# A change to a kernel

A Trainium2 kernel in raw Bass. Each change is traced through the code before it is run; then its result is given, and at the end why.

## The inputs

From the reference program:

~~~python
kernel_name = 'mk_prb_d2_jaxref_r8_2c4117'
~~~

The reference program's inputs, by name, type and shape:

~~~text
L0_attn_x: float32 [2, 1024, 128]
L0_attn_in_proj_w: float32 [512, 128]
L0_attn_conv_w: float32 [256, 1, 4]
L0_attn_conv_b: float32 [256]
L0_attn_A_log: float32 [256, 64]
L0_attn_B_w: float32 [64, 256]
L0_attn_C_w: float32 [64, 256]
L0_attn_D_param: float32 [256]
L0_attn_dt_w: float32 [256, 256]
L0_attn_dt_b: float32 [256]
L0_attn_out_proj_w: float32 [128, 256]
L0_attn_norm_w: float32 [128]
L0_ffn_router_gate: float32 [8, 128]
L0_ffn_w_gate: float32 [8, 512, 128]
L0_ffn_router_up: float32 [8, 128]
L0_ffn_w_up: float32 [8, 512, 128]
L0_ffn_router_down: float32 [8, 512]
L0_ffn_w_down: float32 [8, 128, 512]
L1_attn_Wq: float32 [16, 128, 64]
L1_attn_Wk: float32 [16, 128, 64]
L1_attn_Wv: float32 [16, 128, 64]
L1_attn_Wo: float32 [1024, 128]
L1_attn_gamma: float32 [128]
L1_attn_beta: float32 [128]
L1_ffn_w_up: float32 [512, 128]
L1_ffn_w_down: float32 [128, 512]
~~~

## The kernel

This version passes the check below. Parts that the changes do not touch are left out, as marked.

~~~python
import numpy as np
import concourse.bass as bass
from concourse import mybir
from collections import namedtuple
# ... lines 5 to 10 stand in the diff
AX = mybir.AxisListType
P = 128
B, S, D = 2, 1024, 128
T = B * S
NT = T // P
BLK = 512
INNER, STATE, KW = 256, 64, 4
DH = INNER // P
E, FF = 8, 512
KC = FF // P
H, HS = 16, 64
HP = H // 2
QT = S // P
EPS_LN, EPS_RMS, EPS_LN2, EPS_T = 1e-5, 1e-6, 1e-3, 1e-8
UN = 16
UNITS = STATE // UN
# ... lines 27 to 30 left out
VECS = V_A + DH * STATE
class Memory:
    pass
def prepare(nc, d, m, ps):
    with ExitStack() as ctx:
        sb = lambda n, s, t=FP32: ctx.enter_context(nc.sbuf_tensor(n, s, t))
        sem = lambda n: ctx.enter_context(nc.semaphore(n))
# ... lines 38 to 40 left out
        XP = m.u_mem[:, :].rearrange("p (a s) -> p a s", s=KW - 1 + S)
        bc_p = [XR[:, 8 * i:8 * i + 8, :].rearrange("p a h -> p (a h)").bitcast(BF16) for i in range(2)] + \
               [X[:, 0:8, :].rearrange("p a h -> p (a h)").bitcast(BF16)]
        xc = sb("xc", [P, DH, T])
        sz = sb("sz", [P, DH, T])
# ... lines 46 to 70 left out
        ld_x, ld_w, ld_e, ld_s, ld_c = sem("ld_x"), sem("ld_w"), sem("ld_e"), sem("ld_s"), sem("ld_c")
        consts = sem("p_consts")
        rr_in, rr_sqrt = sem("rr_in"), sem("rr_sqrt")
        v = sem("p_dve")
        a = sem("p_act")
        ln_done, xn_T, tok_T = sem("ln_done"), sem("xn_T"), sem("tok_T")
        zx_mm, zx_out, xc_done = sem("zx_mm"), sem("zx_out"), sem("xc_done")
        cv_ready, mm_dt, mm_bc, sp_abs, sp_exp, sp_relu, sp_ln, dt_done, u_done = [sem(n) for n in (
            "cv_ready", "mm_dt", "mm_bc", "sp_abs", "sp_exp", "sp_relu", "sp_ln", "dt_done", "u_done")]
        bc_hi, bc_done, rt_mm, rt_dif, rt_exp, cb_done, cb_T, cb_cp, cb_out, pt_out, lg = [sem(n) for n in (
# ... lines 81 to 84 left out
        batch_of = lambda x, b: x[:, :, b * S:(b + 1) * S]
        block = ctx.enter_context(nc.Block())
        @block.sync
        def _(sp):
# ... lines 89 to 104 left out
            sp.dma_start(m.xc_dram, xc[:, :, :]).then_inc(cb_out, 16)
            sp.wait_ge(zx_out, 16)
            sp.dma_start(m.sz_dram, sz[:, :, :]).then_inc(cb_out, 16)
            for b in range(B):
                sp.wait_ge(bc_done, 2 * b + 2)
                for q in range(2):
                    for part in range(3):
                        for ic in range(UNITS):
                            r0 = q * STATE + ic * UN
                            o0 = q * 48 + part * UN
                            k0 = 2 * UNITS * b + ic
                            sp.dma_start(m.PT[o0:o0 + UN, k0:k0 + UNITS + 1:UNITS, :],
                                         bc_p[part][r0:r0 + UN, b * S:(b + 1) * S].rearrange("p (k t) -> p k t", t=BLK)).then_inc(pt_out, 16)
            sp.wait_ge(cb_cp, 1)
            sp.dma_start(m.comb_dram[0:NT].rearrange("(g t) e n -> (t e) g n", g=2), cT[:, :, :]).then_inc(cb_out, 16)
            sp.dma_start(m.comb_dram[NT], cT[0:2 * E, 0, :]).then_inc(cb_out, 16)
            sp.wait_ge(pt_out, 16 * 6 * UNITS * B)
            sp.wait_ge(cb_out, 64)
            sp.wait_ge(ld_e, 96)
        @block.gpsimd
        def _(pool):
            nc.gpsimd.memset(XP[:, :, 0:KW - 1], 0.0).then_inc(consts, 1)
            nc.gpsimd.memset(m.zeros[:, :], 0.0)
# ... lines 128 to 134 stand in the diff
        def _(act):
            act.wait_ge(ld_s, 16)
            A_log = vec[:, V_A:V_A + DH * STATE].rearrange("p (c n) -> p c n", c=DH)
            nc.scalar.activation(m.A[:, :, :], A_log, ACT.Exp).then_inc(a, 1)
            act.wait_ge(a, 1)
            nc.scalar.mul(m.A[:, :, :], m.A[:, :, :], -1.0).then_inc(a, 1)
            act.wait_ge(rr_in, 1)
            nc.scalar.activation(rr[:, :, :], rr[:, :, :], ACT.Sqrt).then_inc(rr_sqrt, 1)
            for n, (blk, c) in enumerate(chunks):
                act.wait_ge(zx_mm, n + 1)
                if c < 2:
                    b, t0 = blk // 2, (blk % 2) * BLK
                    nc.scalar.copy(XP[:, c * B + b, KW - 1 + t0:KW - 1 + t0 + BLK], ps[4 + n % 4][:, :]).then_inc(zx_out, 1)
                else:
                    nc.scalar.activation(sz[:, c - 2, blk * BLK:(blk + 1) * BLK], ps[4 + n % 4][:, :], ACT.Silu).then_inc(zx_out, 1)
            def silu_xc(b):
                for c in range(DH):
                    i = b * DH + c
                    act.wait_ge(cv_ready, i + 1)
                    nc.scalar.activation(xc[:, c, b * S:(b + 1) * S], cv[i], ACT.Silu).then_inc(xc_done, 1)
            def high_parts(b):
                for blk in (2 * b, 2 * b + 1):
                    act.wait_ge(mm_bc, blk + 1)
                    nc.scalar.copy(bc_p[0][:, blk * BLK:(blk + 1) * BLK], ps[blk % 2][:, :]).then_inc(bc_hi, 1)
# ... lines 159 to 170 left out
            for b in range(B):
                act.wait_ge(sp_abs, 4 * b + 4)
                nc.scalar.activation(batch_of(m.dt, b), batch_of(m.dt, b), ACT.Exp, scale=-1.0).then_inc(sp_exp, 1)
            for b in range(B):
                act.wait_ge(sp_exp, b + 1)
                nc.scalar.activation(batch_of(m.dt, b), batch_of(m.dt, b), ACT.Ln, bias=m.one[:, 0:1]).then_inc(sp_ln, 1)
        @block.vector
        def _(dve):
# ... lines 179 to 194 left out
            link(nc.vector.tensor_tensor(rr[:, 1, :], rr[:, 1, :], mv[:, :, 1], ALU.mult))
# ... lines 196 to 198 left out
            for t in range(NT):
                ins = nc.vector.tensor_scalar(xn[:, t, :], X[:, t, :], mv[:, t, 0:1], rstd[:, t:t + 1], ALU.subtract, ALU.mult)
            link(ins)
            for t in range(NT):
                nc.vector.tensor_scalar(XR[:, t, :], xn[:, t, :], rms[:, t:t + 1], None, ALU.mult).then_inc(ln_done, 1)
            dve.wait_ge(ld_s, 16)
            nc.vector.tensor_copy(m.Dp[:, :], vec[:, V_D:V_D + DH])
            for q in range(4):
# ... lines 207 to 209 left out
                nc.vector.tensor_scalar(xrT[:, q * BLK:(q + 1) * BLK], ps[5 + 2 * (q % 2)][:, :], norm_w[:, 0:1], None, ALU.mult).then_inc(tok_T, 1)
# ... lines 211 to 214 left out
            for i in range(B * DH):
                b, c = i // DH, i % DH
                row = c * B + b
# ... lines 218 to 220 left out
                link(nc.vector.tensor_scalar(cv[i], XP[:, row, 0:S], conv_w[:, c, 0:1], conv_b[:, c:c + 1], ALU.mult, ALU.add))
                for k in range(1, KW):
                    ins = nc.vector.scalar_tensor_tensor(cv[i], XP[:, row, k:k + S], conv_w[:, c, k:k + 1], cv[i], ALU.mult, ALU.add)
# ... lines 224 to 226 left out
            def split(blk):
                c0 = slice(blk * BLK, (blk + 1) * BLK)
                dve.wait_ge(bc_hi, blk + 1)
                link(nc.vector.tensor_tensor(res[:, blk % 2, :], ps[blk % 2][:, :], bc_p[0][:, c0], ALU.subtract))
                link(nc.vector.tensor_copy(bc_p[1][:, c0], res[:, blk % 2, :]))
                nc.vector.tensor_tensor(bc_p[2][:, c0], res[:, blk % 2, :], bc_p[1][:, c0], ALU.subtract).then_inc(bc_done, 1)
# ... lines 233 to 235 left out
                if i % 4 == 0:
                    dve.wait_ge(xc_done, 3 + b)
                nc.vector.tensor_scalar(rl[b][:, i % 2, (i // 2 % 2) * BLK:(i // 2 % 2 + 1) * BLK], ps[dt_bank[i]][:, :],
                                        dt_b[:, i % 2:i % 2 + 1], 0.0, ALU.add, ALU.max).then_inc(sp_relu, 1)
            dve.wait_ge(rt_mm, 1)
            link(nc.vector.tensor_copy(L[:, :, :].rearrange("p a e -> p (a e)"), ps[3][:, 0:NT * 2 * E]))
            for r in range(NT * 2):
                ins = nc.vector.max(top[:, r, :], L[:, r, :])
            link(ins)
            nc.vector.tensor_tensor(dif[:, :], top[:, :, 1], top[:, :, 0], ALU.subtract).then_inc(rt_dif, 1)
            split(0)
            split(1)
            for r in range(NT * 2):
# ... lines 249 to 254 stand in the diff
            link(ins)
            dve.wait_ge(rt_exp, 1)
            link(nc.vector.tensor_scalar(pr[:, :, 0], dif[:, :], 1.0, None, ALU.add))
            link(nc.vector.reciprocal(pr[:, :, 0], pr[:, :, 0]))
            link(nc.vector.tensor_tensor(pr[:, :, 1], pr[:, :, 0], dif[:, :], ALU.mult))
            for j in range(2):
                link(nc.vector.tensor_tensor(oh[:, j, :, :], oh[:, j, :, :], pr[:, :, j:j + 1].to_broadcast([P, NT * 2, E]), ALU.mult))
# ... lines 262 to 269 stand in the diff
                relu(i)
            for b in range(B):
                dve.wait_ge(sp_relu, 4 * b + 4)
                dve.wait_ge(sp_ln, b + 1)
# ... lines 274 to 280 stand in the diff
            for q in range(4):
                pe.wait_ge(ln_done, 4 * q + 4)
                for k, src in enumerate((xn, XR)):
                    if q >= 2:
                        pe.wait_ge(tok_T, 2 * (q - 2) + k + 1)
                    for j in range(4):
                        ins = nc.tensor.transpose(ps[4 + 2 * (q % 2) + k][:, j * P:(j + 1) * P], src[:, 4 * q + j, :], m.ident[:, :])
                    ins.then_inc(xn_T, 1)
            pe.wait_ge(ld_w, 80)
            pe.wait_ge(tok_T, 8)
            for n, (blk, c) in enumerate(chunks):
                if n >= 4:
                    pe.wait_ge(zx_out, n - 3)
# ... lines 294 to 299 left out
            def product(bank, w, blk):
                for k in range(DH):
                    ins = nc.tensor.matmul(ps[bank][:, :], lhsT=w(k), rhs=xc[:, k, blk * BLK:(blk + 1) * BLK], start=(k == 0), stop=(k == DH - 1))
                return ins
            for b in range(B):
# ... lines 305 to 309 left out
                pe.wait_ge(zx_out, 16)
                for i in range(4 * b, 4 * b + 4):
                    if i in (5, 6):
                        pe.wait_ge(bc_done, i - 2)
                    if i == 7:
                        pe.wait_ge(cb_done, 1)
                        for g in range(2):
                            ins = nc.tensor.transpose(ps[3][:, g * P:(g + 1) * P],
                                                      oh[:, 0, :, :].rearrange("p a e -> p (a e)")[:, g * P:(g + 1) * P], m.ident[:, :])
                        ins.then_inc(cb_T, 1)
                        pe.wait_ge(cb_cp, 1)
                    product(dt_bank[i], lambda k: w_dtT[:, k, (i % 2) * P:(i % 2 + 1) * P], i // 2).then_inc(mm_dt, 1)
def scan_and_experts(nc, d, m, ps):
# ... lines 323 to 330 stand in the diff
        hh = dBx
        hC = sb("hC", [P, RH, DH, BLK])
        carry = sb("carry", [P, STATE, DH])
        cbb, xs, yb = m.cbb, m.xs, m.yb
        act_mem = sb("gate_act", [P, 2, FF])
        sg, gg = act_mem[:, 0, :], act_mem[:, 1, :]
        eo = act_mem[:, :, :].rearrange("p a n -> p (a n)")
        inter = sb("inter", [P, FF])
        interT = sb("interT", [P, KC, P])
        Ld = sb("Ld", [P, E])
        top = sb("topd", [P, E])
        idx = sb("idxd", [P, E], U32)
        idf = sb("idfd", [P, 2])
# ... lines 344 to 348 left out
        s_psB, s_Bs, s_dA, s_dBx, s_psC, s_scan, s_hC, s_y, s_carry = [sem(n) for n in (
            "psB_full", "Bs_full", "dA_full", "dBx_full", "psC_full", "scanned", "hC_full", "y_added", "carried")]
        s_cbb, s_xs, s_gate, s_up, s_tanh, s_gg, s_int, s_intT, s_intE, s_lg, s_lgc, s_dif, s_exp, s_dn0, s_dn1, s_cd, s_cmb, s_sum, s_out, s_q = [
            sem(n) for n in ("cbb_full", "xs_full", "gate_done", "up_done", "tanh_done", "gg_done",
                             "inter_done", "interT_mm", "interT_done", "logits_mm", "logits_out", "dif_done", "exp_done", "down0", "down1",
                             "weights_done", "weighted", "summed", "tile_out", "dve_own")]
        s_zero, s_yst, s_at, s_yout, s_init, s_back = sem("carry_zero"), sem("y_stored"), sem("reached"), sem("y_out"), sem("first_set"), sem("loaded_back")
        OFF = 4
        block = ctx.enter_context(nc.Block())
        def loops(eng, body, start_block, end_block):
            with eng.Fori(0, B, 1) as b:
                cb = b * (2 * STATE)
                with eng.Fori(0, 2, 1) as tc:
                    ct = tc * STATE
                    start_block(cb, ct)
                    with eng.Fori(0, UNITS, 1) as ic:
# ... lines 365 to 368 left out
        def _(sp):
# ... lines 370 to 376 left out
            def end_block(cb, ct):
                blk = (cb + ct) // STATE
# ... lines 379 to 381 left out
            sp.wait_ge(s_yst, 16 * (2 * B + 1))
        @block.scalar
        def _(act):
            act.sem_inc(s_Bs, OFF)
            act.sem_inc(s_dA, OFF)
            def copy_B(N, s):
                act.wait_ge(s_psB, N + (s + 1))
                act.wait_ge(s_dBx, N + (OFF + s - RB + 1))
                nc.scalar.copy(Bs[:, s % RB, :], psB[s % 2][:, :]).then_inc(s_Bs, 1)
            def turned(q):
                act.wait_ge(s_intT, q + 1)
                nc.scalar.copy(interT[:, :, :].rearrange("p k n -> p (k n)"), G[:, :]).then_inc(s_intE, 1)
# ... lines 394 to 396 left out
            def weigh(q, half):
# ... lines 398 to 400 left out
                for j in range(4):
                    e = 4 * half + j
                    ins = nc.scalar.mul(eo[:, e * P:(e + 1) * P], (U, G)[half][:, j * P:(j + 1) * P], cd[:, 0, e:e + 1])
                ins.then_inc(s_cmb, 1)
            def body(cb, ct, n0):
                N = cb + ct + n0
                t0 = (cb + ct) * 8
                q = N // UN
                for s in range(UN):
                    copy_B(N, s)
                    act.wait_ge(s_scan, N + (OFF + s - RA + 1))
                    nc.scalar.activation(dA[:, s % RA, 0, :], m.dt[:, 0, bass.ds(t0, BLK)], ACT.Exp, scale=m.A[:, 0, bass.ds(n0 + s, 1)])
                    nc.scalar.activation(dA[:, s % RA, 1, :], m.dt[:, 1, bass.ds(t0, BLK)], ACT.Exp, scale=m.A[:, 1, bass.ds(n0 + s, 1)]).then_inc(s_dA, 1)
                    if s == 2:
                        turned(q)
                    if s == 5:
                        exp_dif(q)
                    if s == 7:
                        weigh(q, 1)
                    if s == 8:
                        weigh(q, 0)
                    if s == 13:
                        act.wait_ge(s_gate, q + 2)
# ... lines 424 to 430 stand in the diff
            weigh(NT, 0)
        @block.gpsimd
        def _(pool):
            nc.gpsimd.memset(inter[:, :], 0.0).then_inc(s_int, 1)
            nc.gpsimd.memset(m.accx[:, 0, :], 0.0).then_inc(s_init, 1)
            pool.wait_ge(s_init, 1)
            pool.sem_inc(s_dBx, OFF)
            def add_up(q, sq):
                pool.wait_ge(s_cmb, 2 * q + 2)
                n = E * P
                for step in range(3):
                    n //= 2
                    if step:
# ... lines 444 to 446 left out
                pool.sem_inc(s_at, 1)
                a = m.accx[:, bass.ds(q, 1), :].rearrange("p a h -> p (a h)") if not isinstance(q, int) else m.accx[:, q, :]
                nc.gpsimd.tensor_tensor(a, a, eo[:, 0:P], ALU.add).then_inc(s_out, 1)
            def body(cb, ct, n0):
                N = cb + ct + n0
                t0 = (cb + ct) * 8
                q = N // UN
                for s in range(UN):
                    pool.wait_ge(s_Bs, N + (OFF + s + 1))
                    pool.wait_ge(s_hC, N + (OFF + s - RD + 1))
                    pool.sem_inc(s_at, 1)
                    nc.gpsimd.tensor_tensor(dBx[:, s % RD, :, :], m.u[:, :, bass.ds(t0, BLK)],
                                            Bs[:, s % RB, :].unsqueeze(1).to_broadcast([P, DH, BLK]), ALU.mult).then_inc(s_dBx, 1)
                    if s in (3, 6):
# ... lines 461 to 463 left out
                        pool.sem_inc(s_at, 1)
                        nc.gpsimd.tensor_tensor(xs[:, gu * E:(gu + 1) * E, :], cbb[:, gu * E:(gu + 1) * E, :],
                                                m.xnT[:, bass.ds(N * 8, P)].unsqueeze(1).to_broadcast([P, E, P]), ALU.mult).then_inc(s_xs, 1)
# ... lines 467 to 472 left out
            pool.wait_ge(s_yst, 16 * (2 * B))
# ... lines 474 to 481 left out
        def _(dve):
            dve.sem_inc(s_scan, OFF)
            dve.sem_inc(s_hC, OFF)
            dve.sem_inc(s_yst, 16)
            OWN = 7
            def link(ins):
                ins.then_inc(s_q, 1)
            def router(q, step):
                own = q * OWN
# ... lines 491 to 497 left out
                if step == 2:
                    dve.wait_ge(s_q, own + 1)
                    nc.vector.tensor_tensor(dif[:, :], top[:, 1:2], top[:, 0:1], ALU.subtract).then_inc(s_dif, 1)
                    link(nc.vector.max_index(idx[:, :], top[:, :], Ld[:, :]))
                if step == 3:
                    dve.wait_ge(s_q, own + 2)
# ... lines 504 to 507 left out
                if step == 5:
                    dve.wait_ge(s_q, own + 4)
                    link(nc.vector.reciprocal(pr[:, 0:1], pr[:, 0:1]))
                    dve.wait_ge(s_q, own + 5)
                    link(nc.vector.tensor_tensor(pr[:, 1:2], pr[:, 0:1], edif[:, :], ALU.mult))
                if step == 6:
                    nc.vector.tensor_scalar(cd[:, 0, :], m.iota8[:, :], idf[:, 0:1], pr[:, 0:1], ALU.is_equal, ALU.mult)
                    dve.wait_ge(s_q, own + 6)
                    link(nc.vector.tensor_scalar(cd[:, 1, :], m.iota8[:, :], idf[:, 1:2], pr[:, 1:2], ALU.is_equal, ALU.mult))
                if step == 7:
                    dve.wait_ge(s_q, own + 7)
                    nc.vector.tensor_tensor(cd[:, 0, :], cd[:, 0, :], cd[:, 1, :], ALU.add).then_inc(s_cd, 1)
            def times_C(N, s):
                dve.wait_ge(s_psC, N + (s + 1))
                dve.wait_ge(s_y, N + (OFF + s - RH + 1))
                nc.vector.tensor_tensor(hC[:, s % RH, :, :], hh[:, s % RD, :, :],
                                        psC[s % 2][:, :].unsqueeze(1).to_broadcast([P, DH, BLK]), ALU.mult).then_inc(s_hC, 1)
            def body(cb, ct, n0):
                N = cb + ct + n0
                q = N // UN
                for s in range(UN):
                    dve.wait_ge(s_dA, N + (OFF + s + 1))
                    dve.wait_ge(s_dBx, N + (OFF + s + 1))
                    for h in range(DH):
                        ins = nc.vector.tensor_tensor_scan(hh[:, s % RD, h, :], dA[:, s % RA, h, :], dBx[:, s % RD, h, :],
                                                           carry[:, bass.ds(n0 + s, 1), h], ALU.mult, ALU.add)
# ... lines 534 to 540 left out
                    if s == 12:
                        dve.wait_ge(s_tanh, q + 1)
                        nc.vector.scalar_tensor_tensor(gg, sg, 1.0, G[:, :], ALU.add, ALU.mult).then_inc(s_gg, 1)
                    if s == 15:
                        dve.wait_ge(s_gg, q + 1)
                        dve.wait_ge(s_up, q + 2)
                        nc.vector.scalar_tensor_tensor(inter[:, :], gg, 0.5, U[:, :], ALU.mult, ALU.mult).then_inc(s_int, 1)
                    dve.wait_ge(s_scan, N + (OFF + s + 1))
                    nc.vector.tensor_scalar(carry[:, bass.ds(n0 + s, 1), :].rearrange("p n h -> p (n h)"), hh[:, s % RD, :, BLK - 1],
                                            1.0, None, ALU.mult).then_inc(s_carry, 1)
                times_C(N, UN - 1)
            with dve.Fori(0, B, 1) as b:
                cb = b * (2 * STATE)
                nc.vector.memset(carry[:, :, :], 0.0).then_inc(s_zero, 1)
                with dve.Fori(0, 2, 1) as tc:
                    ct = tc * STATE
                    dve.wait_ge(s_zero, b + 1)
                    dve.wait_ge(s_carry, cb + ct)
                    dve.sem_inc(s_at, 1)
                    with dve.Fori(0, UNITS, 1) as ic:
                        body(cb, ct, ic * UN)
                    blk = (cb + ct) // STATE
                    dve.wait_ge(s_y, cb + ct + (OFF + STATE))
# ... lines 564 to 570 left out
        def _(pe):
            pe.sem_inc(s_y, OFF)
            pe.sem_inc(s_gate, 1)
            pe.sem_inc(s_up, 1)
# ... lines 575 to 581 left out
            def bcast_B(N, q, s):
                if s >= 2 or not isinstance(N, int):
# ... lines 584 to 588 left out
            def add_y(N, s):
                pe.wait_ge(s_hC, N + (OFF + s + 1))
                for t in range(4):
                    for h in range(DH):
                        j = t * DH + h
                        ins = nc.tensor.matmul(psY[j // 4][:, (j % 4) * P:(j % 4 + 1) * P], lhsT=hC[:, s % RH, h, t * P:(t + 1) * P],
                                               rhs=m.ident[:, :], is_transpose=True, start=False, stop=False, skip_group_check=True)
# ... lines 596 to 615 left out
            def body(cb, ct, n0):
                N = cb + ct + n0
                q = N // UN
                for s in range(UN):
                    bcast_B(N, q, s + AHEAD)
# ... lines 621 to 634 left out
            def start_block(cb, ct):
                for j in range(2):
                    nc.tensor.matmul(psY[j][:, :], lhsT=m.zeros[:, 0:P], rhs=m.zeros[:, :], start=True, stop=False, skip_group_check=True)
            def end_block(cb, ct):
                pe.wait_ge(s_yout, (cb + ct) // STATE + 1)
            for s in range(AHEAD):
# ... lines 641 to 646 left out
def gate_project_norm(nc, d, m, ps):
    with ExitStack() as ctx:
        sb = lambda n, s, t=FP32: ctx.enter_context(nc.sbuf_tensor(n, s, t))
        sem = lambda n: ctx.enter_context(nc.semaphore(n))
        yg = sb("yg", [P, 2, DH, BLK])
        st6, mv, r1 = sb("n_st6", [P, NT, 6]), sb("n_mv", [P, NT, 2]), sb("n_r", [P, NT])
        y_T, y_dx, y_gated, y_mm, y_acc = [sem(n) for n in ("y_T", "y_dx", "y_gated", "y_mm", "y_acc")]
        n_st, n_in, n_sqrt, n_rec, n_done, n_mm, n_cp = [sem(n) for n in ("n_stats", "n_in", "n_sqrt", "n_rec", "n_done", "n_mm", "n_cp")]
        y, xc, sz = m.y_back, m.xc_back, m.sz_back
        NB4, PER = T // BLK, BLK // P
# ... lines 657 to 688 left out
        def _(pool):
            for k in range(NB4 + 2):
                if k < NB4:
                    for h in range(DH):
                        pool.wait_ge(y_dx, 2 * k + h + 1)
                        nc.gpsimd.tensor_tensor(yg[:, k % 2, h, :], yg[:, k % 2, h, :], sz[:, h, k * BLK:(k + 1) * BLK], ALU.mult).then_inc(y_gated, 1)
        @block.scalar
        def _(act):
            for k in range(NB4):
                c = slice(PER * k, PER * (k + 1))
# ... lines 699 to 701 left out
                nc.scalar.copy(tiles(m.yatt, k), tiles(m.xn2, k))
                act.wait_ge(n_mm, k + 1)
                nc.scalar.copy(m.xn2T[:, k * BLK:(k + 1) * BLK], ps[6 + k % 2][:, :]).then_inc(n_cp, 1)
        @block.vector
        def _(dve):
            for i in range(NB4 + 1):
                if i < NB4:
                    for h in range(DH):
# ... lines 710 to 712 left out
                        nc.vector.scalar_tensor_tensor(yg[:, i % 2, h, :], xc[:, h, i * BLK:(i + 1) * BLK], m.Dp[:, h:h + 1],
                                                       ps[2 * (i % 2) + h][:, :], ALU.mult, ALU.add).then_inc(y_dx, 1)
                if i >= 1:
                    k = i - 1
                    c = slice(PER * k, PER * (k + 1))
# ... lines 718 to 732 left out
                    for t in range(PER * k, PER * (k + 1)):
                        ins = nc.vector.tensor_scalar(m.xn2[:, t, :], m.acc[:, t, :], mv[:, t, 0:1], r1[:, t:t + 1], ALU.subtract, ALU.mult)
                    ins.then_inc(n_done, 1)
def attention(nc, d, m, psum):
# ... lines 737 to 739 left out
    for b in range(B):
        mine = [("s", b, qt, h) for qt in ORDER for h in range(2)]
        for at, w in ((3, 0), (7, 1), (11, 2)):
            mine.insert(at + w, ("p", 1 - b, w, 0))
        entries += mine
    items = [e for e in entries if e[0] == "s"]
    NE, NI, NP = len(entries), len(items), len(items) // 2
    entry_of = [i for i, e in enumerate(entries) if e[0] == "s"]
    last_w = max(i for i, e in enumerate(entries) if e[0] == "p" and e[1] == 1)
    PRO = 3
    LT, LV, LP = 2, 4, 3
    entry = lambda k: entry_of[k % NI] + (k // NI) * NE
    with ExitStack() as ctx:
        sb = lambda n, s, t=FP32: ctx.enter_context(nc.sbuf_tensor(n, s, t))
        sem = lambda n: ctx.enter_context(nc.semaphore(n))
        wqkv = sb("wqkv", [P, 3, P])
# ... lines 756 to 763 stand in the diff
        nmax = sb("nmax", [P, 2])
        rsum = sb("rsum", [P, 8])
        rinv = sb("rinv", [P, 8])
        cst = sb("t_cst", [P, P])
        asum = sb("t_as", [P, 2])
        thrs = sb("t_thr", [P, 4])
        wts = [sb("t_tu", [P, FF]), sb("t_td", [P, FF])]
        low = sb("t_low", [P, FF])
        sqx = sb("t_sqx", [P, NT, D])
        t_ld, t_as, t_thr, t_p = sem("t_ld"), sem("t_as"), sem("t_thr"), sem("t_pool")
        GHOST = BLK + P
        O = sb("O", [P, 2, P])
        OT = sb("OT", [P, 2, P])
        slot = [psum[:, 0:2, :].rearrange("p a t -> p (a t)"), psum[:, 2:4, :].rearrange("p a t -> p (a t)")]
# ... lines 778 to 783 stand in the diff
        block = ctx.enter_context(nc.Block())
        @block.sync
        def _(sp):
            sp.dma_start(wqkv[:, :, :], d.wqkv[0]).then_inc(a_w, 16)
            sp.dma_start(wo[:, 1:HP + 1, :], d.wo).then_inc(a_ld, 16)
            sp.dma_start(identb[:, :], d.identb).then_inc(a_ld, 16)
            sp.dma_start(maskb[:, :], d.maskb).then_inc(a_ld, 16)
            sp.dma_start(m.tw[0][:, :], d.t_upT).then_inc(t_ld, 16)
            sp.dma_start(m.tw[1][:, :], d.t_dnT).then_inc(t_ld, 16)
# ... lines 793 to 808 stand in the diff
            while n > 1:
                n //= 2
                nc.gpsimd.tensor_tensor(sqx[:, :, 0:n] if n > 1 else m.ssx[:, :].unsqueeze(2), sqx[:, :, 0:n], sqx[:, :, n:2 * n], ALU.add).then_inc(t_p, 1)
                pool.wait_ge(t_p, D.bit_length() - n.bit_length() + 1)
            pool.wait_ge(t_thr, 2)
            done = D.bit_length()
            for i in range(2):
                wi, wt, thr = m.tw[i], wts[i], thrs
                nc.gpsimd.tensor_scalar(wt[:, :], wi[:, :], thr[:, i:i + 1], None, ALU.is_gt).then_inc(t_p, 1)
                pool.wait_ge(t_p, done + 1)
                nc.gpsimd.tensor_scalar(low[:, :], wi[:, :], thr[:, 2 + i:3 + i], None, ALU.is_lt).then_inc(t_p, 1)
                pool.wait_ge(t_p, done + 2)
                nc.gpsimd.tensor_tensor(wt[:, :], low[:, :], wt[:, :], ALU.subtract).then_inc(t_p, 1)
                pool.wait_ge(t_p, done + 3)
                nc.gpsimd.tensor_tensor(wt[:, :], wt[:, :], wi[:, :], ALU.add).then_inc(t_p, 1)
                pool.wait_ge(t_p, done + 4)
# ... lines 825 to 830 stand in the diff
            pe.sem_inc(s_PV, OFF - LV)
            pe.sem_inc(s_oT, OFF - LP)
            pe.sem_inc(s_Wo, OFF - LP)
            def project(base, i, e, wbase):
                _, b, w, _ = e
                pe.wait_ge(s_free, base + (OFF + i - 1))
                pe.wait_ge(a_w, wbase)
                if w < 2:
                    for c in range(2):
                        ins = nc.tensor.matmul(slot[i % 2][:, c * BLK:(c + 1) * BLK], lhsT=wqkv[:, w, :],
                                               rhs=m.xn2T[:, b * S + c * BLK:b * S + (c + 1) * BLK], start=True, stop=True)
                else:
                    for t in range(QT):
                        ins = nc.tensor.matmul(slot[i % 2][:, t * P:(t + 1) * P], lhsT=m.xn2T[:, b * S + t * P:b * S + (t + 1) * P],
                                               rhs=wqkv[:, 2, :], start=True, stop=True)
                ins.then_inc(s_full, 1)
# ... lines 847 to 861 stand in the diff
                pe.wait_ge(s_ev, base + (OFF + k + 1))
                pe.wait_ge(s_norm, base + (OFF + k))
                for t in range(qt + 1):
                    ins = nc.tensor.matmul(pO[:, 0:HS], lhsT=PT[:, k % 4, t * P:(t + 1) * P], rhs=V[:, b, t, h * HS:(h + 1) * HS],
                                           start=(t == 0), stop=(t == qt))
                ins.then_inc(s_PV, 1)
            def turn(base, ebase, k):
                _, b, qt, h = items[k % NI]
                pe.wait_ge(s_free, ebase + (OFF + PRO + entry(k) + 1))
                pe.wait_ge(s_ev, base + (OFF + k))
                for t in range(qt + 1):
                    ins = nc.tensor.transpose(pPT[:, t * P:(t + 1) * P], Pr[:, k % 4, t * P:(t + 1) * P], m.ident[:, :])
                ins.then_inc(s_T, 1)
            def pair_turn(pbase, kbase, p):
                pe.wait_ge(s_norm, kbase + (OFF + 2 * p + 2))
# ... lines 877 to 880 left out
                nc.tensor.matmul(pW[:, 0:D], lhsT=OT[:, p % 2, :], rhs=w, start=True, stop=True).then_inc(s_Wo, 1)
            for w in range(3):
                project(0, w, ("p", 0, w, 0), 16)
            pe.wait_ge(t_as, 1)
            nc.tensor.matmul(pW[:, 0:2], lhsT=cst[:, :], rhs=asum[:, :], start=True, stop=True).then_inc(t_thr, 1)
            pe.wait_ge(a_ld, 48)
            pe.wait_ge(a_z, 7)
            pe.wait_ge(t_thr, 2)
            with pe.Fori(0, HP, 1) as hp:
                kb, eb, pb = hp * NI, hp * NE, hp * NP
                wo_of = lambda p: wo[:, bass.ds(hp + (0 if p < 0 else 1), 1), :].rearrange("p a e -> p (a e)")
                k = 0
                for i, e in enumerate(entries):
# ... lines 894 to 899 stand in the diff
                    if k % 2 == 0:
                        pair_turn(pb, kb, k // 2 - LP)
                    else:
                        pair_out(pb, k // 2 - LP, wo_of(k // 2 - LP))
                    k += 1
            kb, pb = HP * NI, HP * NP
            for k in range(2 * LP):
                if k < LV:
                    values(kb, k - LV)
                if k < LT:
                    turn(kb, HP * NE, k - LT)
                if k % 2 == 0:
                    pair_turn(pb, kb, k // 2 - LP)
                else:
                    pair_out(pb, k // 2 - LP, wo[:, HP, :])
        @block.scalar
# ... lines 916 to 946 stand in the diff
                    act.wait_ge(s_T, kb + (OFF + k - 3))
                    nc.scalar.activation(Pr[:, k % 4, 0:n], slot[(PRO + i) % 2][:, 0:n], ACT.Exp, bias=nmax[:, k % 2:k % 2 + 1],
                                         accum_out=rsum[:, k % 8:k % 8 + 1]).then_inc(s_free, 1)
                    if k % 2 == 0:
                        pair_copy(pb, k // 2 - LP)
                    k += 1
            for p in range(LP):
                pair_copy(HP * NP, p - LP)
        @block.vector
        def _(dve):
            dve.sem_inc(s_max, OFF)
            dve.sem_inc(s_ev, OFF - LT)
            dve.sem_inc(s_norm, OFF - LV)
            dve.sem_inc(s_add, OFF - LP)
            nc.vector.memset(PT[:, :, 0:GHOST], 0.0).then_inc(a_z, 1)
            nc.vector.memset(rinv[:, :], 1.0).then_inc(a_z, 1)
            nc.vector.memset(O[:, :, :], 0.0).then_inc(a_z, 1)
# ... lines 964 to 967 left out
            nc.vector.tensor_scalar(thrs[:, 0:2], pW[:, 0:2], 1.0, None, ALU.mult)
            nc.vector.tensor_scalar(thrs[:, 2:4], pW[:, 0:2], -1.0, None, ALU.mult).then_inc(t_thr, 1)
            dve.wait_ge(a_z, 7)
            def normalise(base, pbase, k):
                _, b, qt, h = items[k % NI]
                p = k // 2
                dve.wait_ge(s_PV, base + (OFF + k + 1))
                dve.wait_ge(s_ev, base + (OFF + k + 1))
                if h == 0:
                    dve.wait_ge(s_oT, pbase + (OFF + p - 1))
                nc.vector.tensor_scalar(O[:, p % 2, h * HS:(h + 1) * HS], pO[:, 0:HS], rinv[:, k % 8:k % 8 + 1], None, ALU.mult).then_inc(s_norm, 1)
            def evacuate(base, k):
                n = (items[k % NI][2] + 1) * P
                dve.wait_ge(s_T, base + (OFF + k + 1))
                dve.wait_ge(s_PV, base + (OFF + k - 3))
                nc.vector.reciprocal(rinv[:, k % 8:k % 8 + 1], rsum[:, k % 8:k % 8 + 1])
                nc.vector.tensor_copy(PT[:, k % 4, 0:n], pPT[:, 0:n]).then_inc(s_ev, 1)
            def add(pbase, p):
                _, b, qt, _ = items[(2 * p) % NI]
                dve.wait_ge(s_Wo, pbase + (OFF + p + 1))
                y = m.yatt[:, b * QT + qt, :]
                nc.vector.tensor_tensor(y, y, pW[:, 0:D], ALU.add).then_inc(s_add, 1)
            with dve.Fori(0, HP, 1) as hp:
                kb, eb, pb = hp * NI, hp * NE, hp * NP
                k = 0
                for i, e in enumerate(entries):
# ... lines 994 to 996 left out
                    dve.wait_ge(s_full, eb + (PRO + i + 1))
                    dve.wait_ge(s_free, eb + (OFF + PRO + entry(k - 2) + 1))
                    nc.vector.tensor_reduce(nmax[:, k % 2:k % 2 + 1], slot[(PRO + i) % 2][:, 0:n], AX.X, ALU.max, negate=True).then_inc(s_max, 1)
                    normalise(kb, pb, k - LV)
                    evacuate(kb, k - LT)
# ... lines 1002 to 1004 left out
            kb, pb = HP * NI, HP * NP
            for k in range(2 * LP):
                if k < LV:
                    normalise(kb, pb, k - LV)
                if k < LT:
                    evacuate(kb, k - LT)
                if k % 2:
                    add(pb, k // 2 - LP)
def ternary_and_last(nc, d, m, psum):
    with ExitStack() as ctx:
        sb = lambda n, s, t=FP32: ctx.enter_context(nc.sbuf_tensor(n, s, t))
        sem = lambda n: ctx.enter_context(nc.semaphore(n))
# ... lines 1017 to 1025 left out
        f_v, f_xs, f_up, f_gelu, f_hT, f_hTs, f_dn, f_dns, f_sq, f_sqr, l_in, l_sqrt, l_done, l_pool, f_out, f_fin = [sem("f_" + n) for n in (
# ... lines 1027 to 1031 left out
        def _(sp):
            for g in range(2):
                sp.wait_ge(f_fin, g + 1)
                c = slice(g * NT // 2, (g + 1) * NT // 2)
# ... lines 1036 to 1061 left out
        def _(act):
            nc.scalar.activation(rx[:, :], m.ssx[:, :], ACT.Sqrt, scale=1.0 / D).then_inc(f_xs, 1)
            act.wait_ge(f_xs, 2)
            for t in range(NT + LAG):
                if t < NT:
# ... lines 1067 to 1070 left out
                    nc.scalar.activation(hh[:, t % 4, :], ps[t % 2], ACT.Gelu, scale=rx[:, t:t + 1]).then_inc(f_gelu, 1)
# ... lines 1072 to 1074 left out
                if t == NT:
                    act.wait_ge(f_sq, NT)
                    nc.scalar.activation(rh[:, :], ssh[:, :], ACT.Sqrt, scale=1.0 / FF).then_inc(f_sqr, 1)
                if t >= LAG:
                    act.wait_ge(f_dn, t - LAG + 1)
                    nc.scalar.copy(dn[:, t - LAG, :], ps[4 + (t - LAG) % 2][:, 0:D]).then_inc(f_dns, 1)
        @block.gpsimd
        def _(pool):
            for k, (a, b, op) in enumerate(((m.yatt, 0, ALU.mult), (m.yatt, 1, ALU.add))):
# ... lines 1084 to 1090 left out
        def _(dve):
# ... lines 1092 to 1102 left out
            for t in range(NT):
# ... lines 1104 to 1109 left out
                nc.vector.tensor_tensor_reduce(out=sq[:, :], in0=hh[:, t % 4, :], in1=hh[:, t % 4, :], scale=1.0, scalar=0.0,
                                               op0=ALU.mult, op1=ALU.add, accum_out=ssh[:, t:t + 1]).then_inc(f_sq, 1)
# ... lines 1112 to 1119 left out
                if t in (6, 7, 8, 9):
                    for u in range(4 * (t - 6), 4 * (t - 5)):
                        ins = nc.vector.tensor_scalar(m.yatt[:, u, :], m.yatt[:, u, :], mv[:, u, 0:1], r1[:, u:u + 1], ALU.subtract, ALU.mult)
# ... lines 1123 to 1128 left out
            for t in range(NT):
                dve.wait_ge(f_dns, t + 1)
                ins = nc.vector.scalar_tensor_tensor(m.acc[:, t, :], dn[:, t, :], rh[:, t:t + 1], m.acc[:, t, :], ALU.mult, ALU.add)
                if t % (NT // 2) == NT // 2 - 1:
                    ins.then_inc(f_fin, 1)
def both_layers(nc, d, out, stage=3):
    with ExitStack() as ctx:
        sb = lambda n, s, t=FP32: ctx.enter_context(nc.sbuf_tensor(n, s, t))
        psum = ctx.enter_context(nc.psum_tensor("psum", [P, 8, BLK], FP32))
# ... lines 1138 to 1143 left out
        m.one = sb("one", [P, 1])
        m.iota8 = sb("iota8", [P, E])
        keep = sb("keep", [P, 3, T])
# ... lines 1147 to 1149 left out
        with ExitStack() as mamba:
# ... lines 1151 to 1153 left out
            m.A = sb("A", [P, DH, STATE])
            m.dt = sb("dt", [P, DH, T])
            m.u_mem = sb("u", [P, DH * B * (KW - 1 + S)])
            m.u = m.u_mem[:, 0:DH * T].rearrange("p (h t) -> p h t", h=DH)
            m.PT = sb("PT", [P, UNITS * B * 2 + 1, BLK], BF16)
# ... lines 1159 to 1164 left out
            m.xc_dram, m.sz_dram = dram("xc_dram", (P, DH, T)), dram("sz_dram", (P, DH, T))
            m.y_dram = dram("y_dram", (T // BLK, P, 2 * BLK))
# ... lines 1167 to 1174 left out
        sb = lambda n, s, t=FP32: ctx.enter_context(nc.sbuf_tensor(n, s, t))
# ... lines 1176 to 1180 left out
def layout(i):
# ... lines 1182 to 1189 left out
    o["w_inT"] = c(i["L0_attn_in_proj_w"].T)
    o["w_bcT"] = c(half(np.concatenate([i["L0_attn_B_w"], i["L0_attn_C_w"]], axis=0).T))
    o["w_dtT"] = c(half(i["L0_attn_dt_w"].T))
    o["w_oT"] = c(half(i["L0_attn_out_proj_w"].T))
    o["w_rT"] = c(np.concatenate([i["L0_ffn_router_gate"], i["L0_ffn_router_up"]], axis=0).T)
    o["w_rdT"] = c(i["L0_ffn_router_down"].T.reshape(KC, P, E).transpose(1, 0, 2))
# ... lines 1196 to 1198 left out
    pairs = lambda w: w.reshape(HP, 2, D, HS).transpose(0, 2, 1, 3).reshape(HP, D, P)
    w = np.stack([pairs(i["L1_attn_" + n]) for n in ("Wq", "Wk", "Wv")], axis=2)
    o["wqkv"] = c(np.concatenate([w, np.zeros_like(w[:1])], axis=0))
    o["wo"] = c(i["L1_attn_Wo"].reshape(HP, P, D).transpose(1, 0, 2))
    o["gamma"], o["beta"] = i["L1_attn_gamma"].reshape(1, D), i["L1_attn_beta"].reshape(1, D)
    o["t_upT"] = c(i["L1_ffn_w_up"].T)
    o["t_dnT"] = c(i["L1_ffn_w_down"].T.reshape(KC, P, D).transpose(1, 0, 2).reshape(P, FF))
# ... lines 1206 to 1218 left out
def kernel(**inputs):
# ... lines 1220 to 1228 left out
    return r.results[0]["out"].transpose(1, 0, 2).reshape(B, S, D)
~~~

## The check

Each version is built for the chip and then run in the instruction-level simulator with its race detector on. The run must end, and the outputs must be finite and agree with the reference within bounds. A version can fail by a data race, a semaphore race, a deadlock, NaN or inf, wrong values, a read of memory that it has not written, or a refusal by the build. The simulator fills memory that was never written with NaN and refuses most reads of bytes that still belong to an earlier tile.

## Change 1, to the kernel above

~~~diff
--- before.py
+++ after.py
@@ -5,6 +5,7 @@
 from contextlib import ExitStack
 FP32 = mybir.dt.float32
 BF16 = mybir.dt.bfloat16
+FP32R = mybir.dt.float32r
 U32 = mybir.dt.uint32
 ALU = mybir.AluOpType
 ACT = mybir.ActivationFunctionType
@@ -128,7 +129,7 @@
             nc.gpsimd.memset(m.PT[:, UNITS * B * 2, :], 0.0)
             pool.wait_ge(xc_done, 4)
             pool.wait_ge(dt_done, 1)
-            nc.gpsimd.tensor_tensor(batch_of(m.u, 0), batch_of(m.dt, 0), batch_of(xc, 0), ALU.mult)
+            nc.gpsimd.tensor_tensor(m.u[:, 1, 0:S], m.dt[:, 1, 0:S], xc[:, 1, 0:S], ALU.mult)
             pool.wait_ge(dt_done, 2)
             nc.gpsimd.tensor_tensor(m.u[:, 1, S:T], m.dt[:, 1, S:T], xc[:, 1, S:T], ALU.mult)
         @block.scalar
@@ -249,6 +250,8 @@
                 ins = nc.vector.max_index(idx[:, r, :], top[:, r, :], L[:, r, :])
             link(ins)
             link(nc.vector.tensor_copy(idf[:, :, :], idx[:, :, 0:2]))
+            split(2)
+            split(3)
             for j in range(2):
                 ins = nc.vector.tensor_tensor(oh[:, j, :, :], m.iota8[:, :].unsqueeze(1).to_broadcast([P, NT * 2, E]),
                                               idf[:, :, j:j + 1].to_broadcast([P, NT * 2, E]), ALU.is_equal)
@@ -262,8 +265,6 @@
             nc.vector.tensor_tensor(oh[:, 0, :, :], oh[:, 0, :, :], oh[:, 1, :, :], ALU.add).then_inc(cb_done, 1)
             for i in range(4):
                 relu(i)
-            split(2)
-            split(3)
             dve.wait_ge(cb_T, 1)
             nc.vector.tensor_copy(cT[:, :, :].rearrange("p a n -> p (a n)"), ps[3][:, 0:2 * P]).then_inc(cb_cp, 1)
             for i in range(4, 8):
@@ -274,7 +275,7 @@
                 nc.vector.scalar_tensor_tensor(batch_of(m.dt, b), batch_of(m.dt, b), 1e-4, rl[b][:, :, :], ALU.add, ALU.add).then_inc(dt_done, 1)
             dve.wait_ge(dt_done, 2)
             dve.wait_ge(xc_done, 4)
-            nc.vector.tensor_tensor(m.u[:, 0, S:T], m.dt[:, 0, S:T], xc[:, 0, S:T], ALU.mult)
+            nc.vector.tensor_tensor(m.u[:, 0, :], m.dt[:, 0, :], xc[:, 0, :], ALU.mult)
         @block.tensor
         def _(pe):
             pe.wait_ge(ld_c, 16)
@@ -323,8 +324,8 @@
     with ExitStack() as ctx:
         sb = lambda n, s, t=FP32: ctx.enter_context(nc.sbuf_tensor(n, s, t))
         sem = lambda n: ctx.enter_context(nc.semaphore(n))
-        RA, RD, RH, RB = 4, 4, 4, 2
-        AHEAD = 3
+        RA, RD, RH, RB = 4, 4, 2, 4
+        AHEAD = 4
         Bs = sb("Bs", [P, RB, BLK])
         dA = m.dA
         dBx = sb("dBx", [P, RD, DH, BLK])
@@ -424,7 +425,8 @@
                         act.wait_ge(s_out, q + 1)
                         nc.scalar.activation(sg, G[:, :], ACT.Tanh, scale=0.5).then_inc(s_tanh, 1)
             loops(act, body, nothing, nothing)
-            copy_B(B * 2 * STATE, 0)
+            for s in range(AHEAD - 2):
+                copy_B(B * 2 * STATE, s)
             turned(NT)
             exp_dif(NT)
             weigh(NT, 1)
@@ -756,8 +758,12 @@
         wo = sb("wo", [P, HP + 1, D])
         identb = sb("identb", [P, P], BF16)
         maskb = sb("maskb", [P, P], BF16)
-        qT = sb("qT", [P, B, S])
-        kT = sb("kT", [P, B, S])
+        qs = [[sb(f"q{b}{h}", [P, S], FP32R) for h in range(2)] for b in range(B)]
+        k_hi = [[sb(f"k_hi{b}{h}", [P, S], FP32R) for h in range(2)] for b in range(B)]
+        k_lo = [[sb(f"k_lo{b}{h}", [P, S], FP32R) for h in range(2)] for b in range(B)]
+        x_qk = sb("x_qk", [P, 2, S])
+        q_lo = sb("q_lo", [P, S], FP32R)
+        own = [slice(0, HS), slice(HS, P)]
         V = sb("V", [P, B, QT, P])
         Pr = sb("Pr", [P, 4, S])
         PT = sb("PTs", [P, 4, S])
@@ -778,6 +784,8 @@
         pPT = psum[:, 4:6, :].rearrange("p a t -> p (a t)")
         pO, pW = psum[:, 6, :], psum[:, 7, :]
         a_ld, a_w, a_z = sem("a_ld"), sem("a_w"), sem("a_zero")
+        s_hi, s_lo, s_stk = sem("a_high"), sem("a_low"), sem("a_stacked")
+        STK = 6 * 16
         s_full, s_free, s_max, s_T, s_ev, s_PV, s_norm, s_oT, s_oTs, s_Wo, s_add = [sem("a_" + n) for n in (
             "slot_full", "slot_free", "max", "PT_mm", "PT_out", "O_mm", "O_out", "OT_mm", "OT_out", "Wo_mm", "added")]
         OFF = 8
@@ -793,16 +801,46 @@
             sp.dma_start(cst[:, :], d.half_mean).then_inc(t_ld, 16)
             sp.dma_start(m.gb[:, 0, :], d.gamma.to_broadcast([P, D])).then_inc(t_ld, 16)
             sp.dma_start(m.gb[:, 1, :], d.beta.to_broadcast([P, D])).then_inc(t_ld, 16)
+            def stack(g, b):
+                def copy(to, src, h):
+                    sp.dma_start(to[own[1 - h], :].bitcast(FP32), src[own[h], :].bitcast(FP32)).then_inc(s_stk, 16)
+                sp.wait_ge(s_lo, 4 * g + 2)
+                for h in range(2):
+                    copy(qs[b][h], q_lo, h)
+                sp.wait_ge(s_hi, 2 * g + 2)
+                for h in range(2):
+                    copy(k_hi[b][h], k_hi[b][h], h)
+                sp.wait_ge(s_lo, 4 * g + 4)
+                for h in range(2):
+                    copy(k_lo[b][h], k_lo[b][h], h)
+            stack(0, 0)
             with sp.Fori(0, HP, 1) as hp:
+                stack(2 * hp + 1, 1)
                 sp.wait_ge(s_full, hp * NE + (PRO + last_w + 1))
                 sp.dma_start(wqkv[:, :, :].rearrange("p a e -> p (a e)"),
                              d.wqkv.rearrange("n p a e -> n p (a e)")[bass.ds(hp + 1, 1)].rearrange("n p e -> (n p) e")).then_inc(a_w, 16)
+                stack(2 * hp + 2, 0)
+            sp.wait_ge(s_stk, STK * (2 * HP + 1))
         @block.gpsimd
         def _(pool):
             nc.gpsimd.memset(V[:, 1, :, :], 0.0).then_inc(a_z, 1)
             nc.gpsimd.memset(Pr[:, 4 - LT:4, 0:GHOST], 0.0).then_inc(a_z, 1)
             nc.gpsimd.memset(wo[:, 0, :], 0.0).then_inc(a_z, 1)
             nc.gpsimd.memset(rsum[:, :], 1.0).then_inc(a_z, 1)
+            def low_parts(g, b):
+                for n in range(4):
+                    w, h = n // 2, n % 2
+                    if n or not isinstance(g, int):
+                        pool.wait_ge(s_lo, 4 * g + n)
+                    if h == 0:
+                        pool.wait_ge(s_hi, 2 * g + 1 + w)
+                    if n == 0 and not isinstance(g, int):
+                        pool.wait_ge(s_stk, g * STK)
+                    low, high = (q_lo, k_lo[b][h])[w], (qs, k_hi)[w][b][h]
+                    nc.gpsimd.tensor_tensor(low[own[h], :], x_qk[own[h], w, :], high[own[h], :].bitcast(FP32), ALU.subtract).then_inc(s_lo, 1)
+            pool.wait_ge(a_z, 7)
+            low_parts(0, 0)
+            pool.wait_ge(s_lo, 4)
             nc.gpsimd.tensor_tensor(sqx[:, :, :], m.xn2, m.xn2, ALU.mult).then_inc(t_p, 1)
             pool.wait_ge(t_p, 1)
             n = D
@@ -825,6 +863,9 @@
                 nc.gpsimd.tensor_tensor(wi[:, :], wi[:, :], wt[:, :], ALU.subtract).then_inc(t_p, 1)
                 done += 5
             pool.wait_ge(t_p, done)
+            with pool.Fori(0, HP, 1) as hp:
+                low_parts(2 * hp + 1, 1)
+                low_parts(2 * hp + 2, 0)
         @block.tensor
         def _(pe):
             pe.sem_inc(s_T, OFF - LT)
@@ -847,15 +888,15 @@
             def scores(base, i, e):
                 _, b, qt, h = e
                 n = (qt + 1) * P
-                r = slice(h * HS, (h + 1) * HS)
                 pe.wait_ge(s_free, base + (OFF + i - 1))
                 for c in range(0, n, BLK):
                     w = min(BLK, n - c)
                     last = c + w == n
                     if last:
                         nc.tensor.matmul(slot[i % 2][:, n - P:n], lhsT=identb[:, :], rhs=maskb[:, :], start=True, stop=False, skip_group_check=True)
-                    ins = nc.tensor.matmul(slot[i % 2][:, c:c + w], lhsT=qT[r, b, qt * P:(qt + 1) * P], rhs=kT[r, b, c:c + w],
-                                           start=not last, stop=True, skip_group_check=True)
+                    for part in range(2):
+                        ins = nc.tensor.matmul(slot[i % 2][:, c:c + w], lhsT=qs[b][h][:, qt * P:(qt + 1) * P], rhs=(k_hi, k_lo)[part][b][h][:, c:c + w],
+                                               start=(not last and part == 0), stop=(part == 1), skip_group_check=True)
                 ins.then_inc(s_full, 1)
             def values(base, k):
                 _, b, qt, h = items[k % NI]
@@ -894,6 +935,8 @@
                     if e[0] == "p":
                         project(eb, PRO + i, e, hp * 16 + (16 if e[1] == 1 else 32))
                         continue
+                    if k % (NI // B) == 0:
+                        pe.wait_ge(s_stk, hp * (STK * B) + STK * (e[1] + 1))
                     scores(eb, PRO + i, e)
                     values(kb, k - LV)
                     turn(kb, eb, k - LT)
@@ -916,31 +959,36 @@
         def _(act):
             act.sem_inc(s_free, OFF)
             act.sem_inc(s_oTs, OFF - LP)
-            def projected(base, kbase, i, e, k):
+            def projected(base, kbase, i, e, k, g):
                 _, b, w, _ = e
                 act.wait_ge(s_full, base + (i + 1))
-                if w == 0:
-                    ins = nc.scalar.mul(qT[:, b, :], slot[i % 2], HS ** -0.5)
-                elif w == 1:
-                    ins = nc.scalar.copy(kT[:, b, :], slot[i % 2])
+                if w < 2:
+                    if not isinstance(g, int):
+                        act.wait_ge(s_lo, 4 * g)
+                    scale = (HS ** -0.5, 1.0)[w]
+                    nc.scalar.mul(x_qk[:, w, :], slot[i % 2], scale)
+                    for h in range(2):
+                        ins = nc.scalar.mul((qs, k_hi)[w][b][h][own[h], :], slot[i % 2][own[h], :], scale)
+                    ins.then_inc(s_free, 1)
+                    act.wait_ge(s_free, base + (OFF + i + 1))
+                    act.sem_inc(s_hi, 1)
                 else:
                     if k is not None:
                         act.wait_ge(s_PV, kbase + (OFF + k))
-                    ins = nc.scalar.copy(V[:, b, :, :].rearrange("p t e -> p (t e)"), slot[i % 2])
-                ins.then_inc(s_free, 1)
+                    nc.scalar.copy(V[:, b, :, :].rearrange("p t e -> p (t e)"), slot[i % 2]).then_inc(s_free, 1)
             def pair_copy(pbase, p):
                 act.wait_ge(s_oT, pbase + (OFF + p + 1))
                 act.wait_ge(s_Wo, pbase + (OFF + p - 1))
                 nc.scalar.copy(OT[:, p % 2, :], pW[:, 0:P]).then_inc(s_oTs, 1)
             for w in range(3):
-                projected(0, 0, w, ("p", 0, w, 0), None)
+                projected(0, 0, w, ("p", 0, w, 0), None, 0)
             act.wait_ge(a_z, 7)
             with act.Fori(0, HP, 1) as hp:
                 kb, eb, pb = hp * NI, hp * NE, hp * NP
                 k = 0
                 for i, e in enumerate(entries):
                     if e[0] == "p":
-                        projected(eb, kb, PRO + i, e, 0 if e[1] == 1 else NI // 2)
+                        projected(eb, kb, PRO + i, e, 0 if e[1] == 1 else NI // 2, 2 * hp + (1 if e[1] == 1 else 2))
                         continue
                     n = (e[2] + 1) * P
                     act.wait_ge(s_max, kb + (OFF + k + 1))
~~~

### Trace

1. Hunks in order.
   - `FP32R` is a new dtype name.
   - `prepare`: Pool's first product now makes only `m.u[:, 1, 0:S]`; Vector makes all of `m.u[:, 0, :]`. `split(2)` and `split(3)` move ahead of the one-hot code and the relus (`res`, `bc_p`, `ps[0]`, `ps[1]`, `bc_hi`, `bc_done`).
   - Scan: `RH` 4→2, `RB` 2→4, `AHEAD` 3→4, and the tail copies `AHEAD - 2` B rows.
   - Attention: `qT` and `kT` become `qs`, `k_hi`, `k_lo` (fp32r, 128 rows per head), plus `x_qk` and `q_lo`. New semaphores are `s_hi`, `s_lo`, `s_stk`, with DMAs `stack`, Pool `low_parts`, two matmuls per score chunk and a three-write `projected`.

2. `m.u`. It shares `u_mem` with the `XP` rows (width 1027). Can an early u write destroy conv input? Pool keeps `pool.wait_ge(xc_done, 4)` and Vector keeps its own, so all four conv results have been consumed. Pool covers h=1 over 0..S and S..T, and Vector covers h=0 over 0..T. Each element is written exactly once, and the dt values come after `dt_done` 1 or 2.

3. Moved splits. `split(2)` waits `bc_hi >= 3`, which needs Scalar's `high_parts(1)`, which needs `mm_bc` 3. Can Tensor get there before any relu? The `(5, 6)` waits on `bc_done` 3 and 4 and the `i == 7` wait on `cb_done` come after the B/C products of batch 1. Those waits point to dt 5, 6 and 7 reusing banks 0, 1 and 3. Tensor is therefore not shown waiting for a relu there. Scalar's order around `high_parts(1)` and the head of `relu` are left out. If Scalar waited on `sp_relu` before that copy a cycle would exist, but no printed line does so. `cb_done` still follows on Vector without needing dt 7, and `idf` is linked before the splits.

4. B ring. `copy_B` waits `s_dBx >= N + (4 + s - 4 + 1)`. At N=0, s=0..3 it needs 1..4, met by the initial 4; s=4 needs 5, meaning dBx 0 has finished reading slot 0. A middle trip N=16, s=2 needs 19 and reuses the slot of global row 14, whose product is count 4+15=19. Correct. Pool's read uses the same `s % RB`, and 16 is divisible by 4.

5. hC ring. `times_C` waits `s_y >= N + (4 + s - 2 + 1)`: 3, 4, then 5 at s=2, which is row 0 drained. Both users index `s % RH`. The narrower ring is guarded.

6. `AHEAD`. Tensor issues row s+4 in trip s, and psB has two banks, so row s+4 needs row s+2 copied. Scalar's copy s+2 needs dBx(s-2) and, through dA(s+1), scan(s-3). With hC two deep, scan(s-3) needs hC around s-4 or s-5 and y two rows older still, at about s-6. That is well behind Tensor's position. The rows issued past the end are 0..3 of N=256; the last issue needs copies 0 and 1, exactly what `range(AHEAD - 2)` supplies. Expert steps are the tighter question: `turned(q)` after dA(2) blocks copy 3, which Tensor now needs in trip 1 rather than trip 2. The Tensor lines that issue the transposes are left out, so this remains a risk and not a finding. Space there shrinks: hC loses 8 KiB, Bs gains 4 KiB.

7. Attention space. Removed 16 KiB; added 16+16+16+8+4 = 60 KiB per partition. Printed attention tiles otherwise come to about 63 KiB and `keep` to 24 KiB. The full total cannot be formed, but the printed part is about 147 KiB, against roughly 208 usable by the Trainium skill's SBUF page.

8. Arithmetic. `qs[b][h]` holds q_hi in `own[h]` and q_lo in the other half; both k tiles repeat their values in the two halves. Two products give (q_hi+q_lo)·k_hi and (q_hi+q_lo)·k_lo, the full product. All 128 rows are written: own half by Scalar or Pool, other half by `stack`. The DMAs bitcast both sides to FP32, so there is no cast; the Trainium skill's DMA page says an fp32r destination would cast, which only GpSimd may do.

9. PSUM flags. In the last chunk the mask matmul has `start=True`; part 0 then accumulates on the mask columns and overwrites cleared ones, and part 1 adds everywhere. In an earlier chunk part 0 starts and part 1 adds. This matches the `has_written` rule on the skill's PSUM page.

10. `s_hi`. Scalar increments after waiting for its own `s_free >= base + OFF + i + 1`, and each entry adds exactly one to `s_free`. So x_qk and both high parts have landed. Per g there are two counts, and `2 * g + 1 + w` fits.

11. Reuse of `x_qk`. Scalar at generation g waits `s_lo >= 4g`: all low parts of g-1 done. For g=0 the two w values use separate rows. `q_lo` reuse: Pool waits `s_stk >= 96g`. Reuse of `qs[b]`, two generations later: projection matmuls follow every older score of that batch on Tensor, and Scalar waits `s_full`. The old k_hi DMAs ended before low_parts(g-1), which Scalar awaited.

12. `s_stk` ambiguity: could stack g+1 fill a count meant for g? Its DMAs need s_lo 4(g+1)+2, which Pool raises only after `s_stk >= 96(g+1)`. Its k_hi copies sit behind that same SP wait, so no. Tensor waits 192hp+96 at k=0 and +192 at k=16: 96 and 192 first, 1440 and 1536 last. The end wait is 96·17, matching 1+16 stacks.

13. Deadlock in attention. Pool waits `a_z` 7: four of its own and three Vector memsets at the start. low_parts(0) needs only Scalar's prologue. The ternary part needs `t_thr` 2, from Tensor's matmul before its loop and Vector. Inside the loop the b=1 projections precede k=16, and stack(2hp+1) needs no weight reload. The reload then frees the b=0 projections, which `a_w` guards. No cycle appears.

14. Weighing. The printed guards close every new ring and buffer. The riskiest new access is DMA overwriting q_lo halves beneath Tensor, closed by `pe.wait_ge(s_stk, ...)` together with Pool's `g * STK` wait. What remains is the unseen expert schedule with `AHEAD` 4 and Scalar's order around the splits, either of which would show as a deadlock. The forecast is a pass.

Verdict before the run: it passes the check (chance of passing: 75 in 100).

### Result

The version passed the check.

## Why change 1 passed

A near version failed with a data race:

~~~text
RaceCondition: Serialization hazard (Pool instruction with Q7 core 4 writing SBUF partitions 64-79 then Pool instruction with Q7 core 0 writing SBUF partitions 64-79): the earlier instruction is Pool instruction #385 and engine Pool is only synchronized with Pool instructions through #381 when the current instruction issues; two Q7 cores both reading, or both writing, the same 16 SBUF partitions at the same time can corrupt data and hang the Pool engine (seen on trn2 hardware). Make the Pool engine wait for the earlier instruction's completion before it issues the current one.
Earlier instruction:
[cut]
~~~

From that version to this one (the hunks that bear on the fault; 3 others are left out):

~~~diff
--- before.py
+++ after.py
@@ -829,15 +829,17 @@
             nc.gpsimd.memset(rsum[:, :], 1.0).then_inc(a_z, 1)
             def low_parts(g, b):
-                pool.wait_ge(s_hi, 2 * g + 1)
-                if not isinstance(g, int):
-                    pool.wait_ge(s_stk, g * STK)
-                for h in range(2):
-                    ins = nc.gpsimd.tensor_tensor(q_lo[own[h], :], x_qk[own[h], 0, :], qs[b][h][own[h], :].bitcast(FP32), ALU.subtract)
-                ins.then_inc(s_lo, 1)
-                pool.wait_ge(s_hi, 2 * g + 2)
-                for h in range(2):
-                    ins = nc.gpsimd.tensor_tensor(k_lo[b][h][own[h], :], x_qk[own[h], 1, :], k_hi[b][h][own[h], :].bitcast(FP32), ALU.subtract)
-                ins.then_inc(s_lo, 1)
+                for n in range(4):
+                    w, h = n // 2, n % 2
+                    if n or not isinstance(g, int):
+                        pool.wait_ge(s_lo, 4 * g + n)
+                    if h == 0:
+                        pool.wait_ge(s_hi, 2 * g + 1 + w)
+                    if n == 0 and not isinstance(g, int):
+                        pool.wait_ge(s_stk, g * STK)
+                    low, high = (q_lo, k_lo[b][h])[w], (qs, k_hi)[w][b][h]
+                    nc.gpsimd.tensor_tensor(low[own[h], :], x_qk[own[h], w, :], high[own[h], :].bitcast(FP32), ALU.subtract).then_inc(s_lo, 1)
+            pool.wait_ge(a_z, 7)
             low_parts(0, 0)
+            pool.wait_ge(s_lo, 4)
             nc.gpsimd.tensor_tensor(sqx[:, :, :], m.xn2, m.xn2, ALU.mult).then_inc(t_p, 1)
             pool.wait_ge(t_p, 1)
~~~

The riskiest place is Pool's switch between full-height and half-height operands. In `low_parts` the h=1 subtract starts at partition 64, so its Q7 core 0 writes partitions 64-79. In a 128-partition instruction, core 4 writes them. The deciding rule comes from the message: two cores must not write the same 16 partitions at once. The GPSIMD page adds that consecutive Pool instructions are not a barrier between cores.

Before the first subtract stand four memsets starting at partition 0. `pool.wait_ge(a_z, 7)` counts those four and three Vector memsets, so all have completed.

The near version had only `pool.wait_ge(s_hi, 2 * g + 1)` there, which Scalar raises and which says nothing of the memsets. Its message fits: core 4 at #385, then core 0, with Pool synchronised only through #381. The pair is likely the `rsum` memset and the first h=1 subtract.

In the other direction, `pool.wait_ge(s_lo, 4)` orders the last h=1 subtract before the full-height `sqx` product; the near version lacked that too (not run). Before the loop, `pool.wait_ge(t_p, done)` closes the ternary work. Between the four subtracts, core maps either agree or touch disjoint partitions, so this rule does not need their `s_lo` chain.

On a chip. No chip run of this version is shown, and a pass in the simulator leaves that open.

The trace in hindsight. The forecast was right, but no step tested the overlap of Pool's Q7 cores. Step 13 quotes "Pool waits `a_z` 7: four of its own and three Vector memsets", a correct count, yet uses it only against deadlock; the wait before `sqx` is never tested. Step 14's "The printed guards close every new ring and buffer" therefore rests on an incomplete check.

Step 14 names the wrong guards for "DMA overwriting q_lo halves beneath Tensor". The DMA `copy(qs[b][h], q_lo, h)` reads the tile `q_lo` and writes the halves of `qs` that step 8 says hold q_lo. What keeps that write behind Tensor's older score reads is step 11's chain: the projection's `s_full`, then Scalar's `s_hi`, then Pool's `s_lo`, on which `stack` waits. `pe.wait_ge(s_stk, ...)` only keeps Tensor from reading before the copies land, and Pool's `g * STK` wait keeps Pool from overwriting `q_lo` while a copy still reads it.

The other counts hold when recounted: 19 in step 4, 60 and 63 KiB in step 7, 1440 and 1536 in step 12. Steps 3 and 6 rested on left-out lines, including the bank numbers in step 3; the pass settles both deadlock doubts for this check.

To carry over. When a change adds Pool instructions starting at partition 64 beside full-height ones, map each 16-partition group to its Q7 core from the operand's start partition.
